# A change to a kernel

A Trainium2 kernel in raw Bass. Each change is traced through the code before it is run; then its result is given, and at the end why.

## The inputs

From the reference program:

~~~python
kernel_name = 'mk_decoder_postln_d1_seqx_r4_0bc2cd'
~~~

The reference program's inputs, by name, type and shape:

~~~text
x: float32 [32, 112, 256]
ctx_1024: float32 [32, 375, 256]
mask_BxS2_bf1: bool [32, 375]
L0_attn_W_in: float32 [256, 256]
L0_attn_Kx: float32 [128, 1, 3]
L0_attn_Kz: float32 [128, 1, 3]
L0_attn_W_xproj: float32 [32, 128]
L0_attn_W_dt: float32 [128, 16]
L0_attn_b_dt: float32 [128]
L0_attn_A_log: float32 [128, 8]
L0_attn_D: float32 [128]
L0_attn_W_out: float32 [256, 256]
L0_xattn_Wq: float32 [256, 1024]
L0_xattn_Wk: float32 [256, 1024]
L0_xattn_Wv: float32 [256, 1024]
L0_xattn_Wo: float32 [1024, 256]
L0_xattn_inv_temp: float32 [16]
L0_ffn_Wr: float32 [256, 8]
L0_ffn_br: float32 [8]
L0_ffn_W1: float32 [8, 256, 1024]
L0_ffn_b1: float32 [8, 1024]
L0_ffn_W2: float32 [8, 1024, 256]
L0_ffn_b2: float32 [8, 256]
~~~

## The kernel

This version passes the check below. Parts that the changes do not touch are left out, as marked.

~~~python
from contextlib import ExitStack
import concourse.bass as bass
from concourse import mybir
F32 = mybir.dt.float32
BF16 = mybir.dt.bfloat16
I32 = mybir.dt.int32
U8 = mybir.dt.uint8
ALU = mybir.AluOpType
ACT = mybir.ActivationFunctionType
AX_X = mybir.AxisListType.X
B, T, C = 32, 112, 256
S2 = 375
KC = C // 128
INNER, NSTATE, RANK, TAPS = 128, 8, 16, 3
# ... lines 15 to 20 stand in the diff
SC, NSC = 125, 3
TOPK = 32
E = 8
N = B * T
HID = 1024
HM = HID // 128
CAP = N * 2 // E
NT = CAP // 128
HALF = CAP // 2
CX = C + 2
TB = -(-KC * NT // 4)
NOWHERE = 1 << 20
SEL_STEP, VAL_STEP, COUNT_STEP = 14, 15, 19
GONE = -3e38
LN_EPS = 1e-5
CLIP_LO, CLIP_HI = 1e-4, 1.0
SOFTPLUS_CAP = 10.0
def wait_apart(eng, met, *waits):
    waits = [(sem, value if isinstance(value, int) else eng.to_reg(value)) for sem, value in waits]
    eng.wait_ge(met, 1)
    for sem, value in waits:
        eng.wait_ge(sem, value)
def decoder_kernel(nc, out, ins):
    ctx = ExitStack()
    with ctx:
        def sb(name, shape, dt=F32):
            return ctx.enter_context(nc.sbuf_tensor(name, shape, dt))
        xres = sb("xres", [T, B + 1, CX])
        ident_sb = sb("ident_sb", [128, 128])
        logits = sb("logits", [T, B, E])
# ... lines 51 to 62 stand in the diff
            return ctx.enter_context(nc.sbuf_tensor("m_" + name, shape, dt))
        def ps(name, shape, dt=F32):
            return ctx.enter_context(nc.psum_tensor("m_" + name, shape, dt))
        def sem(name):
# ... lines 67 to 92 stand in the diff
        mv = sb("mv", [T, GB, 2])
        veps = sb("veps", [T, GB])
# ... lines 95 to 309 stand in the diff
        def sb(name, shape, dt=F32):
            return ctx.enter_context(nc.sbuf_tensor("x_" + name, shape, dt))
        def ps(name, shape, dt=F32):
            return ctx.enter_context(nc.psum_tensor("x_" + name, shape, dt))
        def sem(name):
            return ctx.enter_context(nc.semaphore("x_" + name))
        wq = sb("wq", [128, KC, INNERX])
        wk = sb("wk", [128, KC, INNERX])
        wv = sb("wv", [128, KC, INNERX])
        wo = sb("wo", [128, PAIRS, C])
        wr = sb("wr", [128, KC, E])
        br_sb = sb("br_sb", [T, E])
# ... lines 322 to 326 left out
        xT = sb("xT_att", [128, KC, T])
# ... lines 328 to 342 left out
        summed = sb("summed_att", [T, C])
        stats = sb("stats_att", [T, 6])
        mv = sb("mv_att", [T, 2])
        veps = sb("veps_att", [T, 1])
        rstd = sb("rstd_att", [T, 1])
# ... lines 348 to 353 left out
        o_ps = ps("o_ps", [T, 2, 512])
        w_ps = ps("w_ps", [128, 2, 512])
        loaded = sem("att_loaded")
# ... lines 357 to 359 left out
        half_done = sem("att_half_done")
# ... lines 361 to 364 left out
        nmax_done, exp_done, kept_done, p_done = sem("nmax_done"), sem("exp_done"), sem("kept_done"), sem("p_done")
# ... lines 366 to 368 left out
        sum_done, stats_done, mv_done = sem("sum_done"), sem("stats_done_att"), sem("mv_done_att")
        veps_done, rstd_done, x2_done = sem("veps_done_att"), sem("rstd_done_att"), sem("x2_done")
        x2T_done, x2T_copied = sem("x2T_done"), sem("x2T_copied")
        stage_done, x2_kept = sem("stage_done"), sem("x2_kept")
        lg_done, lg_copied = sem("lg_done"), sem("lg_copied")
        LOADS = 16 * 9
        scale = float(DH) ** -0.5
        def run(eng, batch, lead_in, lead_out):
            lead_in((0, 0, 0))
            batch((0, 0, 0), (1, 0, 1), False, True)
            with eng.Fori(0, B // 2 - 1) as i:
                batch((2 * i + 1, i, 1), (2 * i + 2, i + 1, 0), True, True)
                batch((2 * i + 2, i + 1, 0), (2 * i + 3, i + 1, 1), True, True)
            batch((B - 1, B // 2 - 1, 1), (B, B // 2, 0), True, False)
            lead_out((B - 1, B // 2 - 1, 1))
        block = ctx.enter_context(nc.Block())
        @block.sync
        def _(sp):
            sp.dma_start(mask_u8[:], mask).then_inc(loaded, 16)
            sp.dma_start(wq[:], Wq.rearrange("(k p) e -> p k e", p=128)).then_inc(loaded, 16)
            sp.dma_start(temp[:], inv_temp.rearrange("(a h) -> a h", a=1).to_broadcast([128, H])).then_inc(loaded, 16)
            sp.dma_start(wk[:], Wk.rearrange("(k p) e -> p k e", p=128)).then_inc(loaded, 16)
            sp.dma_start(pick[:], mask_pick).then_inc(loaded, 16)
            sp.dma_start(wv[:], Wv.rearrange("(k p) e -> p k e", p=128)).then_inc(loaded, 16)
            sp.dma_start(wo[:], Wo.rearrange("(k p) e -> p k e", p=128)).then_inc(loaded, 16)
            sp.dma_start(wr[:], Wr.rearrange("(k p) e -> p k e", p=128)).then_inc(loaded, 16)
            sp.dma_start(br_sb[:], br.rearrange("(a h) -> a h", a=1).to_broadcast([T, E])).then_inc(loaded, 16)
            src = ctxT.rearrange("b (k p) s -> b p k s", p=128)
            for b in range(2):
                sp.dma_start(ctx_sb[b][:], src[b]).then_inc(ctx_loaded[b], 16)
            with sp.Fori(0, B // 2 - 1) as i:
                for p in range(2):
                    sp.wait_ge(loaded, LOADS)
                    sp.wait_ge(v_done, (2 * i + p) * PAIRS + PAIRS)
                    sp.dma_start(ctx_sb[p][:], src[bass.ds(2 * i + p + 2, 1)].rearrange("b p k s -> p (b k) s")).then_inc(
                        ctx_loaded[p], 16)
# ... lines 405 to 574 left out
        def _(act):
# ... lines 576 to 594 left out
            def prob_copy(b, p, hh):
                n, _, _ = b
# ... lines 597 to 601 left out
            def score_copy(b, p, hh):
                n, _, _ = b
# ... lines 604 to 608 left out
            def exps(b, p, hh):
                n, _, _ = b
                h = 2 * p + hh
                act.wait_ge(nmax_done, n * H + h + 1)
                if not (isinstance(n, int) and n == 0 and h < 4):
                    act.wait_ge(pT_done, n * H + (h - 3))
                act.activation(prob[:, h % 4, :], s_sb[:, h % 4, :], ACT.Exp, bias=nmax[:, h % 4:h % 4 + 1], scale=scale,
                               accum_out=full_sum[:, h:h + 1]).then_inc(exp_done, 1)
            def out_copy(b, half):
                n, _, _ = b
                act.wait_ge(oT_done, n * 2 + half + 1)
                if not (isinstance(n, int) and n == 0):
                    act.wait_ge(wo_done, n)
                act.activation(oT[:, 4 * half:4 * half + 4, :].rearrange("p q t -> p (q t)"), w_ps[:, 1, 0:4 * T],
                               ACT.Copy).then_inc(oT_copied, 1)
# ... lines 624 to 630 stand in the diff
            def lead_in(b):
                x_copy(0)
                for p in range(PAIRS):
                    keys_queries(b, p)
                    if p > 1:
                        values(b, p - 2)
                x_copy(1)
                score_copy(b, 0, 0)
# ... lines 639 to 691 left out
            def norm(n):
                pool.wait_ge(veps_done, n + 1)
                pool.tensor_tensor(rstd[:], veps[:], neghalf[:], ALU.pow).then_inc(rstd_done, 1)
# ... lines 695 to 744 left out
        def _(dve):
            def half_out(b, half, part):
                n, _, _ = b
# ... lines 748 to 764 left out
            def residual(b, part):
                n, _, _ = b
                xr = xres[:, bass.ds(n, 1), 0:C].rearrange("p b c -> p (b c)")
                if part == 0:
                    dve.wait_ge(wo_done, n + 1)
                    dve.tensor_tensor(summed[:], w_ps[0:T, 1, 0:C], xr, ALU.add).then_inc(sum_done, 1)
                if part == 1:
                    dve.wait_ge(sum_done, n + 1)
                    dve.bn_stats(stats[:], summed[:]).then_inc(stats_done, 1)
                if part == 2:
                    dve.wait_ge(wq_done, 1)
                    dve.wait_ge(stats_done, n + 1)
                    dve.bn_aggr(mv[:], stats[:]).then_inc(mv_done, 1)
                if part == 3:
                    dve.wait_ge(mv_done, n + 1)
# ... lines 780 to 787 stand in the diff
                dve.wait_ge(lg_done, n + 1)
                dve.tensor_tensor(logits[:, bass.ds(n, 1), :].rearrange("p b e -> p (b e)"), w_ps[0:T, 1, 0:E], br_sb[:],
                                  ALU.add).then_inc(lg_copied, 1)
            def before(b):
                return (b[0] - 1, None, None)
            def lead_in(b):
                dve.memset(v[:, :, :, DH:DH + 1], 1.0)
                dve.memset(mask_bias[:], 0.0).then_inc(masked, 1)
                dve.wait_ge(masked, 1)
                dve.wait_ge(loaded, LOADS)
                dve.tensor_scalar(mask_bias[0:B, :], mask_u8[:], 1.0, 1e30, ALU.subtract, ALU.mult).then_inc(masked, 1)
                for k in range(KC):
                    w = wq[:, k, :].rearrange("p (h d) -> p h d", h=H)
                    last = dve.tensor_tensor(w, w, temp[:].unsqueeze(2).to_broadcast([128, H, DH]), ALU.mult)
                last.then_inc(wq_done, 1)
            def batch(b, nb, has_prev, has_next):
                n = b[0]
                for j in range(PAIRS):
                    for r in range(TOPK // 8):
                        for hh in range(2):
                            h = 2 * j + hh
                            src = s_sb[:, h % 4, :] if r == 0 else work[:, hh, :]
# ... lines 810 to 842 left out
def expert_phase(nc, xres, logits, ident_sb, lower, W1, b1T, W2, b2, fin, xg, out):
    ctx = ExitStack()
    with ctx:
        def sb(name, shape, dt=F32):
            return ctx.enter_context(nc.sbuf_tensor("e_" + name, shape, dt))
        def ps(name, shape, dt=F32):
            return ctx.enter_context(nc.psum_tensor("e_" + name, shape, dt))
        def sem(name):
            return ctx.enter_context(nc.semaphore("e_" + name))
# ... lines 852 to 858 left out
        sel = sb("sel", [T, B, E], BF16)
# ... lines 860 to 878 left out
        ysum = sb("ysum_e", [128, 2, C])
        yrow = [sb(f"yrow{i}", [128, NT, C]) for i in range(2)]
        part = [sb(f"part{i}", [T, 2, GB, C]) for i in range(2)]
        stats = sb("stats_e", [T, GB, 6])
        mv = sb("mv_e", [T, GB, 2])
        veps = sb("veps_e", [T, GB])
        rstd = sb("rstd_e", [T, GB])
        neghalf = sb("neghalf_e", [T, GB])
        t_ps = ps("t_ps", [128, 2, 512])
        h_ps = ps("h_ps_e", [128, 4, 512])
        y_ps = ps("y_ps", [128, 2, 512])
# ... lines 890 to 892 left out
        exp_done = sem("gate_exp_done")
# ... lines 894 to 899 left out
        h_done, h_copied = sem("h_done_e"), sem("h_copied")
        y_done, y_added, y_scaled = sem("y_done_e"), sem("y_added"), sem("y_scaled")
# ... lines 902 to 904 left out
        stats_done, mv_done, veps_done, rstd_done = sem("stats_done_e"), sem("mv_done_e"), sem("veps_done_e"), sem("rstd_done_e")
        norm_done = sem("norm_done_e")
        o_sent = [sem(f"o_sent{i}") for i in range(2)]
        block = ctx.enter_context(nc.Block())
# ... lines 909 to 1058 left out
        def _(dve):
# ... lines 1060 to 1063 left out
            def step(ins):
                ins.then_inc(d, 1)
                n[0] += 1
                dve.wait_ge(d, n[0])
# ... lines 1068 to 1131 left out
            for g in range(GROUPS):
                pt = part[g % 2]
                xr = xres[:, g * GB:(g + 1) * GB, 0:C]
# ... lines 1135 to 1137 left out
                dve.tensor_tensor(pt[:, 0], pt[:, 0], xr, ALU.add).then_inc(add2_done, 1)
                dve.wait_ge(add2_done, g + 1)
                for b in range(GB):
                    last = dve.bn_stats(stats[:, b, :], pt[:, 0, b, :])
                last.then_inc(stats_done, 1)
                dve.wait_ge(stats_done, g + 1)
                for b in range(GB):
                    last = dve.bn_aggr(mv[:, b, :], stats[:, b, :])
                last.then_inc(mv_done, 1)
                dve.wait_ge(mv_done, g + 1)
                dve.tensor_scalar(veps[:], mv[:, :, 1], LN_EPS, None, ALU.add).then_inc(veps_done, 1)
                dve.wait_ge(rstd_done, g + 1)
# ... lines 1150 to 1175 stand in the diff
    from concourse import bacc
    from concourse.bass_utils import run_bass_kernel_spmd
    a = {k: np.asarray(v) for k, v in inputs.items()}
    tri = np.triu(np.ones((T, T)), 1)
# ... lines 1180 to 1188 stand in the diff
        "W_inT": a["L0_attn_W_in"].T,
        "Kx": a["L0_attn_Kx"],
        "Kz": a["L0_attn_Kz"],
        "W_xprojT": a["L0_attn_W_xproj"].T,
        "W_dtT": a["L0_attn_W_dt"].T,
        "b_dt": a["L0_attn_b_dt"],
        "A_log": a["L0_attn_A_log"],
        "D": a["L0_attn_D"],
        "W_outT": a["L0_attn_W_out"].T,
        "ctxT": a["ctx_1024"].transpose(0, 2, 1),
        "mask": a["mask_BxS2_bf1"].view(np.uint8),
# ... lines 1200 to 1216 left out
    feeds, ins = {}, {}
    for name, value in arrays.items():
        value = np.ascontiguousarray(value)
        feeds[f"in_{name}"] = value
        ins[name] = nc.dram_tensor(f"in_{name}", value.shape, mybir.dt.from_np(value.dtype), kind="ExternalInput").ap()
# ... lines 1222 to 1225 left out
~~~

## The check

Each version is built for the chip and then run in the instruction-level simulator with its race detector on. The run must end, and the outputs must be finite and agree with the reference within bounds. A version can fail by a data race, a semaphore race, a deadlock, NaN or inf, wrong values, a read of memory that it has not written, or a refusal by the build. The simulator fills memory that was never written with NaN and refuses most reads of bytes that still belong to an earlier tile.

## Change 1, to the kernel above

~~~diff
--- before.py
+++ after.py
@@ -15,6 +15,8 @@
 GB = 4
 GROUPS = B // GB
 GT = GB * T
+DT_AT, BC_AT, BC_ROWS = 32, (0, 64, 96), 112
+BLANK_ROWS = 8
 H, DH = 16, 64
 INNERX = H * DH
 PAIRS = H // 2
@@ -51,12 +53,11 @@
         fin = nc.dram_tensor("fin", [2 * N, C], F32).ap()
         xg = nc.dram_tensor("xg", [E * CAP, CX], F32).ap()
         state_space_phase(nc, xres, ident_sb, ins["xT"], ins["x"], ins["W_inT"], ins["Kx"], ins["Kz"], ins["W_xprojT"],
-                          ins["W_dtT"], ins["b_dt"], ins["A_log"], ins["D"], ins["W_outT"], ins["rows_sel"], ins["ident"])
-        clear_phase(nc, fin, xg)
+                          ins["W_dtT"], ins["b_dt"], ins["A_log"], ins["D"], ins["W_outT"], ins["rows_sel"], ins["ident"], fin, xg)
         attention_phase(nc, xres, logits, ident_sb, ins["ctxT"], ins["mask"], ins["mask_pick"], ins["Wq"], ins["Wk"], ins["Wv"],
                         ins["Wo"], ins["inv_temp"], ins["Wr"], ins["br"])
         expert_phase(nc, xres, logits, ident_sb, ins["lower"], ins["W1"], ins["b1T"], ins["W2"], ins["b2"], fin, xg, out)
-def state_space_phase(nc, xres, ident_sb, xT, x, W_inT, Kx, Kz, W_xprojT, W_dtT, b_dt, A_log, D, W_outT, rows_sel, ident):
+def state_space_phase(nc, xres, ident_sb, xT, x, W_inT, Kx, Kz, W_xprojT, W_dtT, b_dt, A_log, D, W_outT, rows_sel, ident, fin, xg):
     ctx = ExitStack()
     with ctx:
         def sb(name, shape, dt=F32):
@@ -67,26 +68,30 @@
             return ctx.enter_context(nc.semaphore("m_" + name))
         w_in = sb("w_in", [128, KC, 2 * INNER])
         w_xp = sb("w_xp", [INNER, RANK + 2 * NSTATE])
-        w_dt = sb("w_dt", [RANK, INNER])
+        w_rep = sb("w_rep", [INNER, BC_ROWS])
+        w_dt = sb("w_dt", [DT_AT + RANK, INNER])
         w_out = sb("w_out", [INNER, 2, C])
         taps = sb("taps", [INNER, 2, TAPS])
         bdt = sb("bdt", [INNER, 1])
         skip = sb("skip", [INNER, 1])
+        dskip = sb("dskip", [INNER, INNER])
         alog = sb("alog", [INNER, NSTATE])
         aneg = sb("aneg", [INNER, NSTATE])
-        atmp = sb("atmp", [INNER, 3, NSTATE])
-        sel = sb("sel", [2 * NSTATE, 2 * NSTATE, 128])
-        bc_sign = sb("bc_sign", [2 * NSTATE, 1])
-        xt = sb("xt", [128, KC, GT])
+        atmp = sb("atmp", [INNER, 2, NSTATE])
+        sel = sb("sel", [BC_ROWS, 2 * NSTATE, 128], BF16)
+        bc_sign = sb("bc_sign", [BC_ROWS, 1])
+        blank = sb("blank", [128, BLANK_ROWS, CX])
+        xt = [sb(f"xt{i}", [128, KC, GT]) for i in range(2)]
         pad = sb("pad", [INNER, 2, GB, T + 2])
         conv = sb("conv", [INNER, 2, GT])
-        xz = sb("xz", [INNER, 2, GT])
-        dt_sb = sb("dt_sb", [RANK, GT])
-        bc_sb = sb("bc_sb", [2 * NSTATE, GT])
+        xz = [sb(f"xz{i}", [INNER, 2, GT]) for i in range(2)]
+        dt_sb = sb("dt_sb", [DT_AT + RANK, GT])
+        bc = sb("bc", [BC_ROWS, GT])
+        bc_rest = sb("bc_rest", [BC_ROWS, GT])
+        bc_parts = [sb(f"bc_parts{i}", [BC_ROWS, GT], BF16) for i in range(2)]
         dl = sb("dl", [INNER, 4, GT])
-        decay = sb("decay", [INNER, NSTATE, GT])
+        decay = [sb(f"decay{i}", [INNER, NSTATE, GT]) for i in range(2)]
         drive = sb("drive", [INNER, NSTATE, GT])
-        ysum = sb("ysum", [INNER, GT])
         y = sb("y", [INNER, GT])
         stats = sb("stats", [T, GB, 6])
         summed = sb("summed", [T, GB, C])
@@ -95,215 +100,382 @@
         rstd = sb("rstd", [T, GB])
         neghalf = sb("neghalf", [T, GB])
         h_ps = ps("h_ps", [128, 2, 512])
-        p_ps = ps("p_ps", [128, 2, 512])
-        row_ps = ps("row_ps", [128, 4, 512])
+        p_ps = ps("p_ps", [128, 512])
+        row_ps = ps("row_ps", [128, 2, 512])
+        y_ps = ps("y_ps", [128, 512])
+        o_ps = ps("o_ps", [T, 2, 512])
         loaded = sem("weights_loaded")
-        x_loaded = sem("x_loaded")
-        ready = sem("setup_ready")
-        a_step = sem("a_step")
-        half_done = sem("half_done")
-        h_done = sem("h_done")
-        pad_done = sem("pad_done")
-        taps_done = sem("taps_done")
-        conv_done = sem("conv_done")
-        xz_done = sem("xz_done")
-        proj_done = sem("proj_done")
-        dtbc_done = sem("dtbc_done")
-        draw_done = sem("draw_done")
-        dcap_done = sem("dcap_done")
-        exp_done = sem("exp_done")
-        log_done = sem("log_done")
-        um_done = sem("um_done")
-        dfix_done = sem("dfix_done")
-        dsum_done = sem("dsum_done")
-        delta_done = sem("delta_done")
-        decay_done = sem("decay_done")
-        row_done = sem("row_done")
-        row_used = sem("row_used")
-        clip_done = sem("clip_done")
-        drive_done = sem("drive_done")
-        starts_done = sem("starts_done")
-        scan_done = sem("scan_done")
-        reduce_done = sem("reduce_done")
-        y_done = sem("y_done")
-        out_done = sem("out_done")
-        res_done = sem("res_done")
-        stats_done = sem("stats_done")
-        mv_done = sem("mv_done")
-        veps_done = sem("veps_done")
-        rstd_done = sem("rstd_done")
-        norm_done = sem("norm_done")
-        LOADS = 14
+        x_loaded = [sem(f"x_loaded{i}") for i in range(2)]
+        ready, a_step, half_done, set_done = sem("setup_ready"), sem("a_step"), sem("half_done"), sem("set_done")
+        blank_done, cleared = sem("blank_done"), sem("cleared")
+        h_done, pad_done, taps_done, conv_done = sem("h_done"), sem("pad_done"), sem("taps_done"), sem("conv_done")
+        xz_done, proj_done, bc_done, dt_done = sem("xz_done"), sem("proj_done"), sem("bc_done"), sem("dt_done")
+        part_done, rest_done, split_done = sem("part_done"), sem("rest_done"), sem("split_done")
+        draw_done, dcap_done, exp_done, log_done = sem("draw_done"), sem("dcap_done"), sem("exp_done"), sem("log_done")
+        um_done, dfix_done, dsum_done, delta_done = sem("um_done"), sem("dfix_done"), sem("dsum_done"), sem("delta_done")
+        decay_done, row_done, row_used = sem("decay_done"), sem("row_done"), sem("row_used")
+        clip_done, drive_done, starts_done, scan_done = sem("clip_done"), sem("drive_done"), sem("starts_done"), sem("scan_done")
+        ysum_done, y_done, out_done, res_done = sem("ysum_done"), sem("y_done"), sem("out_done"), sem("res_done")
+        stats_done, mv_done, veps_done = sem("stats_done"), sem("mv_done"), sem("veps_done")
+        rstd_done, norm_done = sem("rstd_done"), sem("norm_done")
+        LOADS = 16 * 11
+        NR = 2 * NSTATE
+        def run(eng, project, step, finish):
+            project((0, 0, 0))
+            step((0, 0, 0), (1, 0, 1))
+            with eng.Fori(0, GROUPS // 2 - 1) as i:
+                step((2 * i + 1, i, 1), (2 * i + 2, i + 1, 0))
+                step((2 * i + 2, i + 1, 0), (2 * i + 3, i + 1, 1))
+            step((GROUPS - 1, GROUPS // 2 - 1, 1), None)
+            finish((GROUPS - 1, GROUPS // 2 - 1, 1))
+        def is_first(k, below=1):
+            return isinstance(k, int) and k < below
         block = ctx.enter_context(nc.Block())
         @block.sync
         def _(sp):
+            def load(k, q):
+                xt_src = xT.rearrange("(k p) n -> p k n", p=128)
+                x_src = x.rearrange("b t c -> t b c")
+                if isinstance(k, int):
+                    sp.dma_start(xt[q][:], xt_src[:, :, k * GT:(k + 1) * GT]).then_inc(x_loaded[q], 16)
+                    sp.dma_start(xres[:, k * GB:(k + 1) * GB, 0:C], x_src[:, k * GB:(k + 1) * GB, :]).then_inc(x_loaded[q], 16)
+                else:
+                    sp.dma_start(xt[q][:], xt_src[:, :, bass.ds(k * GT, GT)]).then_inc(x_loaded[q], 16)
+                    sp.dma_start(xres[:, bass.ds(k * GB, GB), 0:C], x_src[:, bass.ds(k * GB, GB), :]).then_inc(x_loaded[q], 16)
             sp.dma_start(w_in[:], W_inT.rearrange("(k p) e -> p k e", p=128)).then_inc(loaded, 16)
-            sp.dma_start(w_xp[:], W_xprojT).then_inc(loaded, 16)
-            sp.dma_start(w_dt[:], W_dtT).then_inc(loaded, 16)
-            sp.dma_start(w_out[:], W_outT.rearrange("(k p) e -> p k e", p=128)).then_inc(loaded, 16)
+            load(0, 0)
             sp.dma_start(taps[:, 0, :], Kx.rearrange("c a k -> c (a k)")).then_inc(loaded, 16)
             sp.dma_start(taps[:, 1, :], Kz.rearrange("c a k -> c (a k)")).then_inc(loaded, 16)
+            sp.dma_start(w_xp[:], W_xprojT).then_inc(loaded, 16)
+            sp.dma_start(w_dt[DT_AT:DT_AT + RANK, :], W_dtT).then_inc(loaded, 16)
             sp.dma_start(bdt[:], b_dt.rearrange("(c a) -> c a", a=1)).then_inc(loaded, 16)
             sp.dma_start(skip[:], D.rearrange("(c a) -> c a", a=1)).then_inc(loaded, 16)
             sp.dma_start(alog[:], A_log).then_inc(loaded, 16)
+            sp.dma_start(ident_sb[:], ident).then_inc(loaded, 16)
             sp.dma_start(sel[:], rows_sel).then_inc(loaded, 16)
-            sp.dma_start(ident_sb[:], ident).then_inc(loaded, 16)
-            with sp.Fori(0, GROUPS) as g:
-                sp.wait_ge(loaded, 16 * 11)
-                sp.wait_ge(h_done, g)
-                sp.wait_ge(x_loaded, 32 * g)
-                sp.dma_start(xt[:], xT.rearrange("(k p) n -> p k n", p=128)[:, :, bass.ds(g * GT, GT)]).then_inc(x_loaded, 16)
-                sp.dma_start(xres[:, bass.ds(g * GB, GB), 0:C], x.rearrange("b t c -> t b c")[:, bass.ds(g * GB, GB), :]).then_inc(x_loaded, 16)
+            sp.dma_start(w_out[:], W_outT.rearrange("(k p) e -> p k e", p=128)).then_inc(loaded, 16)
+            load(1, 1)
+            sp.wait_ge(blank_done, 2)
+            n = 0
+            for i in range(E * CAP // (128 * BLANK_ROWS)):
+                sp.dma_start(xg.rearrange("(i p r) c -> i p r c", p=128, r=BLANK_ROWS)[i], blank[:]).then_inc(cleared, 16)
+                n += 1
+            for i in range(2 * N // (128 * BLANK_ROWS)):
+                sp.dma_start(fin.rearrange("(i p r) c -> i p r c", p=128, r=BLANK_ROWS)[i], blank[:, :, 0:C]).then_inc(cleared, 16)
+                n += 1
+            with sp.Fori(0, GROUPS // 2 - 1) as i:
+                for q in range(2):
+                    sp.wait_ge(loaded, LOADS)
+                    sp.wait_ge(h_done, 2 * i + q + 1)
+                    load(2 * i + q + 2, q)
+            sp.wait_ge(cleared, 16 * n)
         @block.tensor
         def _(pe):
-            pe.wait_ge(loaded, 16 * 11)
-            with pe.Fori(0, GROUPS) as g:
-                pe.wait_ge(x_loaded, 32 * (g + 1))
-                pe.wait_ge(dcap_done, g)
+            def h_product(k, half_k, q):
+                pe.wait_ge(x_loaded[q], 32 * (half_k + 1))
+                if not is_first(k):
+                    pe.wait_ge(pad_done, 2 * k)
+                    pe.wait_ge(dcap_done, k)
                 for half in range(2):
-                    for k in range(KC):
-                        mm = pe.matmul(h_ps[:, half, 0:GT], w_in[:, k, half * INNER:(half + 1) * INNER], xt[:, k, :],
-                                       start=(k == 0), stop=(k == KC - 1))
+                    for c in range(KC):
+                        mm = pe.matmul(h_ps[:, half, 0:GT], w_in[:, c, half * INNER:(half + 1) * INNER], xt[q][:, c, :],
+                                       start=(c == 0), stop=(c == KC - 1))
                 mm.then_inc(h_done, 1)
-                pe.wait_ge(xz_done, g + 1)
-                pe.wait_ge(res_done, g)
-                pe.matmul(p_ps[0:RANK, 0, 0:GT], w_xp[:, 0:RANK], xz[:, 0, :], start=True, stop=True)
-                pe.matmul(p_ps[0:2 * NSTATE, 1, 0:GT], w_xp[:, RANK:], xz[:, 0, :], start=True, stop=True).then_inc(proj_done, 1)
-                pe.wait_ge(dtbc_done, g + 1)
-                pe.matmul(h_ps[:, 0, 0:GT], w_dt[:], dt_sb[:], start=True, stop=True).then_inc(draw_done, 1)
-                for r in range(2 * NSTATE):
-                    n = g * (2 * NSTATE) + (r - 4)
-                    if r >= 4:
-                        pe.wait_ge(row_used, n + 1)
-                    else:
-                        pe.wait_ge(row_used, g * (2 * NSTATE))
-                    pe.matmul(row_ps[:, r % 4, 0:GT], sel[:, r, :], bc_sb[:], start=True, stop=True).then_inc(row_done, 1)
-                pe.wait_ge(y_done, g + 1)
+            def low_rank(k, q):
+                pe.wait_ge(xz_done, 2 * k + 1)
+                if not is_first(k):
+                    pe.wait_ge(dt_done, k)
+                pe.matmul(p_ps[0:BC_ROWS, 0:GT], w_rep[:], xz[q][:, 0, :], start=True, stop=True).then_inc(proj_done, 1)
+            def raw_delta(k):
+                pe.wait_ge(dt_done, k + 1)
+                pe.matmul(h_ps[:, 0, 0:GT], w_dt[DT_AT:DT_AT + RANK, :], dt_sb[DT_AT:DT_AT + RANK, :],
+                          start=True, stop=True).then_inc(draw_done, 1)
+            def row(k, q, r):
+                if not (is_first(k) and r < 2):
+                    pe.wait_ge(row_used, k * NR + (r - 1))
+                pe.matmul(row_ps[:, r % 2, 0:GT], sel[:, r, :], bc_parts[q][:], start=True, stop=True).then_inc(row_done, 1)
+            def out_product(k, q):
+                pe.wait_ge(y_done, k + 1)
+                if not is_first(k):
+                    pe.wait_ge(res_done, k)
                 for b in range(GB):
                     at = slice((b % 2) * C, (b % 2 + 1) * C)
-                    pe.matmul(p_ps[0:T, b // 2, at], y[:, b * T:(b + 1) * T], w_out[:, 0, :], start=True, stop=False)
-                    mm = pe.matmul(p_ps[0:T, b // 2, at], xz[:, 1, b * T:(b + 1) * T], w_out[:, 1, :], start=False, stop=True)
+                    pe.matmul(o_ps[:, b // 2, at], y[:, b * T:(b + 1) * T], w_out[:, 0, :], start=True, stop=False)
+                    mm = pe.matmul(o_ps[:, b // 2, at], xz[q][:, 1, b * T:(b + 1) * T], w_out[:, 1, :], start=False, stop=True)
                 mm.then_inc(out_done, 1)
+            def project(a):
+                k, half_k, q = a
+                pe.wait_ge(loaded, LOADS)
+                h_product(k, half_k, q)
+                pe.wait_ge(ready, 1)
+                low_rank(k, q)
+                raw_delta(k)
+            def step(a, nx):
+                k, _, q = a
+                pe.wait_ge(split_done, k + 1)
+                row(k, q, 0)
+                row(k, q, 1)
+                if nx:
+                    h_product(*nx)
+                for r in range(2, NSTATE):
+                    row(k, q, r)
+                if not is_first(k):
+                    out_product(k - 1, 1 - q)
+                row(k, q, NSTATE)
+                row(k, q, NSTATE + 1)
+                if nx:
+                    low_rank(nx[0], nx[2])
+                    raw_delta(nx[0])
+                if not is_first(k):
+                    pe.wait_ge(y_done, k)
+                pe.matmul(y_ps[:, 0:GT], dskip[:], xz[q][:, 0, :], start=True, stop=False)
+                for s in range(NSTATE):
+                    pe.wait_ge(row_used, k * NR + NSTATE + s + 1)
+                    mm = pe.matmul(y_ps[:, 0:GT], ident_sb[:], drive[:, s, :], start=False, stop=(s == NSTATE - 1))
+                    if s + 2 < NSTATE:
+                        row(k, q, NSTATE + s + 2)
+                mm.then_inc(ysum_done, 1)
+            def finish(a):
+                out_product(a[0], a[2])
+            run(pe, project, step, finish)
         @block.scalar
         def _(act):
-            act.wait_ge(loaded, 16 * 11)
-            act.activation(atmp[:, 0, :], alog[:], ACT.Abs).then_inc(a_step, 1)
-            act.wait_ge(a_step, 1)
-            act.activation(atmp[:, 0, :], atmp[:, 0, :], ACT.Exp, scale=-1.0).then_inc(a_step, 1)
-            act.wait_ge(a_step, 2)
-            act.activation(atmp[:, 0, :], atmp[:, 0, :], ACT.Ln, bias=1.0).then_inc(a_step, 1)
-            act.wait_ge(ready, 1)
-            with act.Fori(0, GROUPS) as g:
-                act.wait_ge(h_done, g + 1)
-                act.wait_ge(conv_done, 2 * g)
+            def pad_copy(k):
+                act.wait_ge(h_done, k + 1)
+                if not is_first(k):
+                    act.wait_ge(conv_done, 2 * k)
                 for half in range(2):
                     act.activation(pad[:, half, :, 1:T + 1], h_ps[:, half, 0:GT].rearrange("p (b t) -> p b t", b=GB),
                                    ACT.Copy).then_inc(pad_done, 1)
-                act.wait_ge(out_done, g)
+            def silu(k, q):
+                if not is_first(k, 2):
+                    act.wait_ge(out_done, k - 1)
                 for half in range(2):
-                    act.wait_ge(conv_done, 2 * g + half + 1)
-                    act.activation(xz[:, half, :], conv[:, half, :], ACT.Silu).then_inc(xz_done, 1) if half else \
-                        act.activation(xz[:, half, :], conv[:, half, :], ACT.Silu)
-                act.wait_ge(proj_done, g + 1)
-                act.activation(bc_sb[:], p_ps[0:2 * NSTATE, 1, 0:GT], ACT.Tanh, scale=bc_sign[:, 0:1])
-                act.activation(dt_sb[:], p_ps[0:RANK, 0, 0:GT], ACT.Copy).then_inc(dtbc_done, 1)
-                act.wait_ge(dcap_done, g + 1)
+                    act.wait_ge(conv_done, 2 * k + half + 1)
+                    act.activation(xz[q][:, half, :], conv[:, half, :], ACT.Silu).then_inc(xz_done, 1)
+            def low_rank(k):
+                act.wait_ge(proj_done, k + 1)
+                if not is_first(k):
+                    act.wait_ge(split_done, k)
+                act.activation(bc[:], p_ps[0:BC_ROWS, 0:GT], ACT.Tanh, scale=bc_sign[:, 0:1]).then_inc(bc_done, 1)
+                act.activation(dt_sb[DT_AT:DT_AT + RANK, :], p_ps[DT_AT:DT_AT + RANK, 0:GT], ACT.Copy).then_inc(dt_done, 1)
+            def soft(k):
+                act.wait_ge(dcap_done, k + 1)
                 act.activation(dl[:, 1, :], dl[:, 0, :], ACT.Exp).then_inc(exp_done, 1)
-                act.wait_ge(exp_done, g + 1)
+                act.wait_ge(exp_done, k + 1)
                 act.activation(dl[:, 2, :], dl[:, 1, :], ACT.Ln, bias=1.0).then_inc(log_done, 1)
-                act.wait_ge(delta_done, g + 1)
+            def decays(k, q):
+                act.wait_ge(delta_done, k + 1)
+                if not is_first(k, 2):
+                    act.wait_ge(scan_done, k - 1)
                 for s in range(NSTATE):
-                    last = act.activation(decay[:, s, :], dl[:, 0, :], ACT.Exp, scale=aneg[:, s:s + 1])
+                    last = act.activation(decay[q][:, s, :], dl[:, 0, :], ACT.Exp, scale=aneg[:, s:s + 1])
                 last.then_inc(decay_done, 1)
+            def y_copy(k):
+                act.wait_ge(ysum_done, k + 1)
+                if not is_first(k):
+                    act.wait_ge(out_done, k)
+                act.activation(y[:], y_ps[:, 0:GT], ACT.Copy).then_inc(y_done, 1)
+            def project(a):
+                k, _, q = a
+                act.wait_ge(loaded, LOADS)
+                act.activation(atmp[:, 0, :], alog[:], ACT.Abs).then_inc(a_step, 1)
+                act.wait_ge(a_step, 1)
+                act.activation(atmp[:, 0, :], atmp[:, 0, :], ACT.Exp, scale=-1.0).then_inc(a_step, 1)
+                act.wait_ge(a_step, 2)
+                act.activation(atmp[:, 0, :], atmp[:, 0, :], ACT.Ln, bias=1.0).then_inc(a_step, 1)
+                act.wait_ge(set_done, 1)
+                pad_copy(k)
+                silu(k, q)
+                act.wait_ge(ready, 1)
+                low_rank(k)
+                soft(k)
+                decays(k, q)
+            def step(a, nx):
+                k, _, q = a
+                if not is_first(k):
+                    y_copy(k - 1)
+                if nx:
+                    pad_copy(nx[0])
+                    silu(nx[0], nx[2])
+                    low_rank(nx[0])
+                    soft(nx[0])
+                    decays(nx[0], nx[2])
+            def finish(a):
+                y_copy(a[0])
+            run(act, project, step, finish)
         @block.gpsimd
         def _(pool):
             pool.memset(neghalf[:], -0.5).then_inc(half_done, 1)
             pool.wait_ge(half_done, 1)
-            with pool.Fori(0, GROUPS) as g:
-                pool.wait_ge(veps_done, g + 1)
+            def split(k, q):
+                mid, low = BC_AT[1], BC_AT[2]
+                waits = [(bc_done, k + 1)]
+                if not is_first(k, 2):
+                    waits.append((row_done, (k - 1) * NR))
+                wait_apart(pool, half_done, *waits)
+                pool.tensor_copy(bc_parts[q][:], bc[:]).then_inc(part_done, 1)
+                pool.wait_ge(part_done, 2 * k + 1)
+                pool.tensor_tensor(bc_rest[mid:, :], bc[mid:, :], bc_parts[q][mid:, :], ALU.subtract).then_inc(rest_done, 1)
+                wait_apart(pool, half_done, (rest_done, 2 * k + 1))
+                pool.tensor_copy(bc_parts[q][mid:, :], bc_rest[mid:, :]).then_inc(part_done, 1)
+                pool.wait_ge(part_done, 2 * k + 2)
+                pool.tensor_tensor(bc_rest[low:, :], bc_rest[low:, :], bc_parts[q][low:, :], ALU.subtract).then_inc(rest_done, 1)
+                wait_apart(pool, half_done, (rest_done, 2 * k + 2))
+                pool.tensor_copy(bc_parts[q][low:, :], bc_rest[low:, :]).then_inc(split_done, 1)
+            def power(k):
+                pool.wait_ge(veps_done, k + 1)
                 pool.tensor_tensor(rstd[:], veps[:], neghalf[:], ALU.pow).then_inc(rstd_done, 1)
+            def project(a):
+                split(a[0], a[2])
+            def step(a, nx):
+                if not is_first(a[0]):
+                    power(a[0] - 1)
+                if nx:
+                    split(nx[0], nx[2])
+            def finish(a):
+                power(a[0])
+            run(pool, project, step, finish)
         @block.vector
         def _(dve):
-            dve.memset(pad[:], 0.0)
-            dve.memset(xres[:, B, :], 0.0)
-            dve.memset(bc_sign[:], 1.0).then_inc(starts_done, 1)
-            dve.wait_ge(starts_done, 1)
-            dve.memset(bc_sign[0:NSTATE, :], -1.0)
-            dve.wait_ge(a_step, 3)
-            dve.wait_ge(loaded, 16 * 11)
-            dve.scalar_tensor_tensor(atmp[:, 1, :], alog[:], 0.0, atmp[:, 0, :], ALU.max, ALU.add).then_inc(starts_done, 1)
-            dve.wait_ge(starts_done, 2)
-            dve.tensor_scalar(aneg[:], atmp[:, 1, :], 1e-4, -1.0, ALU.add, ALU.mult).then_inc(ready, 1)
-            with dve.Fori(0, GROUPS) as g:
+            def convolve(k):
                 for tap in range(TAPS):
                     for half in range(2):
                         src = pad[:, half, :, tap:tap + T]
                         dst = conv[:, half, :].rearrange("p (b t) -> p b t", b=GB)
-                        k = taps[:, half, tap:tap + 1]
+                        w = taps[:, half, tap:tap + 1]
                         if tap == 0:
-                            dve.wait_ge(pad_done, 2 * g + half + 1)
-                            dve.tensor_scalar(dst, src, k, None, ALU.mult).then_inc(taps_done, 1)
+                            dve.wait_ge(pad_done, 2 * k + half + 1)
+                            if not is_first(k):
+                                dve.wait_ge(xz_done, 2 * k + (half - 1))
+                            dve.tensor_scalar(dst, src, w, None, ALU.mult).then_inc(taps_done, 1)
                         else:
-                            dve.wait_ge(taps_done, g * 4 + (tap - 1) * 2 + half + 1)
-                            dve.scalar_tensor_tensor(dst, src, k, dst, ALU.mult, ALU.add).then_inc(
+                            dve.wait_ge(taps_done, k * 4 + (tap - 1) * 2 + half + 1)
+                            dve.scalar_tensor_tensor(dst, src, w, dst, ALU.mult, ALU.add).then_inc(
                                 taps_done if tap == 1 else conv_done, 1)
-                dve.wait_ge(draw_done, g + 1)
-                dve.wait_ge(decay_done, g)
-                dve.tensor_scalar(dl[:, 0, :], h_ps[:, 0, 0:GT], bdt[:, 0:1], SOFTPLUS_CAP, ALU.add, ALU.min).then_inc(dcap_done, 1)
-                dve.wait_ge(exp_done, g + 1)
-                dve.tensor_scalar(dl[:, 3, :], dl[:, 1, :], 1.0, -1.0, ALU.add, ALU.add).then_inc(um_done, 1)
-                dve.wait_ge(um_done, g + 1)
-                dve.tensor_tensor(dl[:, 3, :], dl[:, 1, :], dl[:, 3, :], ALU.subtract).then_inc(dfix_done, 1)
-                dve.wait_ge(dfix_done, g + 1)
-                dve.wait_ge(log_done, g + 1)
-                dve.tensor_tensor(dl[:, 3, :], dl[:, 2, :], dl[:, 3, :], ALU.add).then_inc(dsum_done, 1)
-                dve.wait_ge(dsum_done, g + 1)
-                dve.tensor_scalar(dl[:, 0, :], dl[:, 3, :], CLIP_LO, CLIP_HI, ALU.max, ALU.min).then_inc(delta_done, 1)
+            def delta(k, part):
+                if part == 0:
+                    dve.wait_ge(draw_done, k + 1)
+                    if not is_first(k):
+                        dve.wait_ge(decay_done, k)
+                    dve.tensor_scalar(dl[:, 0, :], h_ps[:, 0, 0:GT], bdt[:, 0:1], SOFTPLUS_CAP, ALU.add, ALU.min).then_inc(dcap_done, 1)
+                if part == 1:
+                    dve.wait_ge(exp_done, k + 1)
+                    dve.tensor_scalar(dl[:, 3, :], dl[:, 1, :], 1.0, -1.0, ALU.add, ALU.add).then_inc(um_done, 1)
+                if part == 2:
+                    dve.wait_ge(um_done, k + 1)
+                    dve.tensor_tensor(dl[:, 3, :], dl[:, 1, :], dl[:, 3, :], ALU.subtract).then_inc(dfix_done, 1)
+                if part == 3:
+                    dve.wait_ge(dfix_done, k + 1)
+                    dve.wait_ge(log_done, k + 1)
+                    dve.tensor_tensor(dl[:, 3, :], dl[:, 2, :], dl[:, 3, :], ALU.add).then_inc(dsum_done, 1)
+                if part == 4:
+                    dve.wait_ge(dsum_done, k + 1)
+                    dve.tensor_scalar(dl[:, 0, :], dl[:, 3, :], CLIP_LO, CLIP_HI, ALU.max, ALU.min).then_inc(delta_done, 1)
+            def norm(k, part):
+                if part == 0:
+                    dve.wait_ge(out_done, k + 1)
+                    for h in range(2):
+                        if isinstance(k, int):
+                            xr = xres[:, k * GB + 2 * h:k * GB + 2 * h + 2, 0:C]
+                        else:
+                            xr = xres[:, bass.ds(k * GB + 2 * h, 2), 0:C]
+                        last = dve.tensor_tensor(summed[:, 2 * h:2 * h + 2, :], o_ps[:, h, :].rearrange("p (b c) -> p b c", b=2),
+                                                 xr, ALU.add)
+                    last.then_inc(res_done, 1)
+                if part == 1:
+                    dve.wait_ge(res_done, k + 1)
+                    for b in range(GB):
+                        last = dve.bn_stats(stats[:, b, :], summed[:, b, :])
+                    last.then_inc(stats_done, 1)
+                if part == 2:
+                    wait_apart(dve, ready, (stats_done, k + 1))
+                    for b in range(GB):
+                        last = dve.bn_aggr(mv[:, b, :], stats[:, b, :])
+                    last.then_inc(mv_done, 1)
+                if part == 3:
+                    dve.wait_ge(mv_done, k + 1)
+                    dve.tensor_scalar(veps[:], mv[:, :, 1], LN_EPS, None, ALU.add).then_inc(veps_done, 1)
+                if part == 4:
+                    dve.wait_ge(rstd_done, k + 1)
+                    for b in range(GB):
+                        if isinstance(k, int):
+                            xr = xres[:, k * GB + b, 0:C]
+                        else:
+                            xr = xres[:, bass.ds(k * GB + b, 1), 0:C].rearrange("p b c -> p (b c)")
+                        last = dve.tensor_scalar(xr, summed[:, b, :], mv[:, b, 0:1], rstd[:, b:b + 1], ALU.subtract, ALU.mult)
+                    last.then_inc(norm_done, 1)
+            def project(a):
+                k, _, q = a
+                dve.memset(pad[:], 0.0).then_inc(set_done, 1)
+                dve.memset(blank[:], 0.0).then_inc(blank_done, 1)
+                dve.memset(xres[:, B, :], 0.0)
+                dve.memset(w_rep[:], 0.0)
+                dve.memset(bc_sign[:], 1.0).then_inc(set_done, 1)
+                dve.wait_ge(blank_done, 1)
+                dve.memset(blank[:, :, C + 1:CX].bitcast(I32), NOWHERE).then_inc(blank_done, 1)
+                dve.wait_ge(set_done, 2)
+                dve.wait_ge(loaded, LOADS)
+                for at in BC_AT:
+                    dve.memset(bc_sign[at:at + NSTATE, :], -1.0)
+                    dve.tensor_copy(w_rep[:, at:at + NR], w_xp[:, RANK:])
+                dve.tensor_copy(w_rep[:, DT_AT:DT_AT + RANK], w_xp[:, 0:RANK])
+                dve.tensor_scalar(dskip[:], ident_sb[:], skip[:, 0:1], None, ALU.mult)
+                dve.wait_ge(a_step, 3)
+                dve.scalar_tensor_tensor(atmp[:, 1, :], alog[:], 0.0, atmp[:, 0, :], ALU.max, ALU.add).then_inc(set_done, 1)
+                dve.wait_ge(set_done, 3)
+                dve.tensor_scalar(aneg[:], atmp[:, 1, :], 1e-4, -1.0, ALU.add, ALU.mult).then_inc(ready, 1)
+                convolve(k)
+                for part in range(5):
+                    delta(k, part)
+            def step(a, nx):
+                k, _, q = a
+                dve.wait_ge(decay_done, k + 1)
+                dve.tensor_scalar(decay[q][:], decay[q][:], CLIP_LO, CLIP_HI, ALU.max, ALU.min).then_inc(clip_done, 1)
                 for s in range(NSTATE):
-                    dve.wait_ge(row_done, g * (2 * NSTATE) + s + 1)
-                    dve.tensor_tensor(drive[:, s, :], row_ps[:, s % 4, 0:GT], xz[:, 0, :], ALU.mult).then_inc(row_used, 1)
-                dve.wait_ge(decay_done, g + 1)
-                dve.tensor_scalar(decay[:], decay[:], CLIP_LO, CLIP_HI, ALU.max, ALU.min).then_inc(clip_done, 1)
-                dve.wait_ge(clip_done, g + 1)
-                dve.wait_ge(row_used, g * (2 * NSTATE) + NSTATE)
-                dve.scalar_tensor_tensor(drive[:], decay[:], 1.0, drive[:], ALU.subtract, ALU.mult).then_inc(drive_done, 1)
-                dve.wait_ge(drive_done, g + 1)
-                dve.memset(decay[:].rearrange("p s (b t) -> p s b t", b=GB)[:, :, :, 0:1], 0.0).then_inc(starts_done, 1)
-                dve.wait_ge(starts_done, g + 3)
-                dve.tensor_tensor_scan(drive[:].rearrange("p s t -> p (s t)"), decay[:].rearrange("p s t -> p (s t)"),
+                    dve.wait_ge(row_done, k * NR + s + 1)
+                    if s == 0 and not is_first(k):
+                        dve.wait_ge(ysum_done, k)
+                    dve.tensor_tensor(drive[:, s, :], row_ps[:, s % 2, 0:GT], xz[q][:, 0, :], ALU.mult).then_inc(row_used, 1)
+                if nx:
+                    convolve(nx[0])
+                if not is_first(k):
+                    norm(k - 1, 0)
+                dve.wait_ge(clip_done, k + 1)
+                dve.wait_ge(row_used, k * NR + NSTATE)
+                dve.scalar_tensor_tensor(drive[:], decay[q][:], 1.0, drive[:], ALU.subtract, ALU.mult).then_inc(drive_done, 1)
+                if not is_first(k):
+                    norm(k - 1, 1)
+                dve.wait_ge(drive_done, k + 1)
+                dve.memset(decay[q][:].rearrange("p s (b t) -> p s b t", b=GB)[:, :, :, 0:1], 0.0).then_inc(starts_done, 1)
+                if not is_first(k):
+                    norm(k - 1, 2)
+                if nx:
+                    delta(nx[0], 0)
+                dve.wait_ge(starts_done, k + 1)
+                dve.tensor_tensor_scan(drive[:].rearrange("p s t -> p (s t)"), decay[q][:].rearrange("p s t -> p (s t)"),
                                        drive[:].rearrange("p s t -> p (s t)"), 0.0, ALU.mult, ALU.add).then_inc(scan_done, 1)
-                dve.wait_ge(scan_done, g + 1)
+                if not is_first(k):
+                    norm(k - 1, 3)
+                if nx:
+                    delta(nx[0], 1)
+                    delta(nx[0], 2)
                 for s in range(NSTATE):
-                    dve.wait_ge(row_done, g * (2 * NSTATE) + NSTATE + s + 1)
-                    dve.tensor_tensor(drive[:, s, :], row_ps[:, s % 4, 0:GT], drive[:, s, :], ALU.mult).then_inc(row_used, 1)
-                dve.wait_ge(row_used, (g + 1) * (2 * NSTATE))
-                dve.tensor_reduce(ysum[:], drive[:].rearrange("p s t -> p t s"), AX_X, ALU.add).then_inc(reduce_done, 1)
-                dve.wait_ge(reduce_done, g + 1)
-                dve.scalar_tensor_tensor(y[:], xz[:, 0, :], skip[:, 0:1], ysum[:], ALU.mult, ALU.add).then_inc(y_done, 1)
-                dve.wait_ge(out_done, g + 1)
-                dve.wait_ge(x_loaded, 32 * (g + 1))
-                for h in range(2):
-                    xr = xres[:, bass.ds(g * GB + 2 * h, 2), 0:C]
-                    last = dve.tensor_tensor(summed[:, 2 * h:2 * h + 2, :], p_ps[0:T, h, :].rearrange("p (b c) -> p b c", b=2),
-                                             xr, ALU.add)
-                last.then_inc(res_done, 1)
-                dve.wait_ge(res_done, g + 1)
-                for b in range(GB):
-                    last = dve.bn_stats(stats[:, b, :], summed[:, b, :])
-                last.then_inc(stats_done, 1)
-                dve.wait_ge(ready, 1)
-                dve.wait_ge(stats_done, g + 1)
-                for b in range(GB):
-                    last = dve.bn_aggr(mv[:, b, :], stats[:, b, :])
-                last.then_inc(mv_done, 1)
-                dve.wait_ge(mv_done, g + 1)
-                dve.tensor_scalar(veps[:], mv[:, :, 1], LN_EPS, None, ALU.add).then_inc(veps_done, 1)
-                dve.wait_ge(rstd_done, g + 1)
-                for b in range(GB):
-                    xr = xres[:, bass.ds(g * GB + b, 1), 0:C].rearrange("p b c -> p (b c)")
-                    last = dve.tensor_scalar(xr, summed[:, b, :], mv[:, b, 0:1], rstd[:, b:b + 1], ALU.subtract, ALU.mult)
-                last.then_inc(norm_done, 1)
-            dve.wait_ge(norm_done, GROUPS)
+                    dve.wait_ge(row_done, k * NR + NSTATE + s + 1)
+                    if s == 0:
+                        dve.wait_ge(scan_done, k + 1)
+                    dve.tensor_tensor(drive[:, s, :], row_ps[:, s % 2, 0:GT], drive[:, s, :], ALU.mult).then_inc(row_used, 1)
+                    if s == 2 and nx:
+                        delta(nx[0], 3)
+                    if s == 3 and nx:
+                        delta(nx[0], 4)
+                if not is_first(k):
+                    norm(k - 1, 4)
+            def finish(a):
+                for part in range(5):
+                    norm(a[0], part)
+                dve.wait_ge(norm_done, GROUPS)
+            run(dve, project, step, finish)
 def attention_phase(nc, xres, logits, ident_sb, ctxT, mask, mask_pick, Wq, Wk, Wv, Wo, inv_temp, Wr, br):
     ctx = ExitStack()
     with ctx:
@@ -624,7 +796,6 @@
             def x2_copy(b):
                 n, _, _ = b
                 act.wait_ge(x2T_done, n + 1)
-                act.wait_ge(lg_done, n)
                 act.activation(x2T[:].rearrange("p k t -> p (k t)"), w_ps[:, 1, 0:KC * T], ACT.Copy).then_inc(x2T_copied, 1)
             def before(b):
                 return (b[0] - 1, None, None)
@@ -780,8 +951,6 @@
                     dve.tensor_scalar(veps[:], mv[:, 1:2], LN_EPS, None, ALU.add).then_inc(veps_done, 1)
                 if part == 4:
                     dve.wait_ge(rstd_done, n + 1)
-                    dve.wait_ge(x2T_done, n)
-                    dve.wait_ge(x2_kept, n)
                     dve.tensor_scalar(x2[:], summed[:], mv[:, 0:1], rstd[:, 0:1], ALU.subtract, ALU.mult).then_inc(x2_done, 1)
             def logit_copy(b):
                 n, _, _ = b
@@ -1150,26 +1319,6 @@
                 for b in range(GB):
                     last = dve.tensor_scalar(pt[:, 0, b, :], pt[:, 0, b, :], mv[:, b, 0:1], rstd[:, b:b + 1], ALU.subtract, ALU.mult)
                 last.then_inc(norm_done, 1)
-def clear_phase(nc, fin, xg):
-    R = 8
-    with nc.sbuf_tensor("blank", [128, R, CX], F32) as blank, nc.semaphore("blank_done") as blank_done, \
-            nc.semaphore("cleared") as cleared, nc.Block() as block:
-        @block.vector
-        def _(dve):
-            dve.memset(blank[:], 0.0).then_inc(blank_done, 1)
-            dve.wait_ge(blank_done, 1)
-            dve.memset(blank[:, :, C + 1:CX].bitcast(I32), NOWHERE).then_inc(blank_done, 1)
-        @block.sync
-        def _(sp):
-            sp.wait_ge(blank_done, 2)
-            n = 0
-            for i in range(E * CAP // (128 * R)):
-                sp.dma_start(xg.rearrange("(i p r) c -> i p r c", p=128, r=R)[i], blank[:]).then_inc(cleared, 16)
-                n += 1
-            for i in range(2 * N // (128 * R)):
-                sp.dma_start(fin.rearrange("(i p r) c -> i p r c", p=128, r=R)[i], blank[:, :, 0:C]).then_inc(cleared, 16)
-                n += 1
-            sp.wait_ge(cleared, 16 * n)
 def kernel(**inputs):
     import ml_dtypes
     import numpy as np
@@ -1180,9 +1329,10 @@
     pick_rows = np.zeros((128, B, T), ml_dtypes.bfloat16)
     for b in range(B):
         pick_rows[b, b] = 1
-    spread = np.zeros((2 * NSTATE, 2 * NSTATE, 128), np.float32)
-    for r in range(2 * NSTATE):
-        spread[r, r] = 1
+    spread = np.zeros((BC_ROWS, 2 * NSTATE, 128), ml_dtypes.bfloat16)
+    for at in BC_AT:
+        for r in range(2 * NSTATE):
+            spread[at + r, r] = 1
     arrays = {
         "x": a["x"],
         "xT": a["x"].reshape(N, C).T,
~~~

### Trace

1. Hunks in order.
- Constants: `DT_AT=32`, `BC_AT=(0,64,96)`, `BC_ROWS=112`, `BLANK_ROWS=8`.
- Caller: `clear_phase` call dropped; `fin`, `xg` passed in.
- Buffers: `w_rep`, `dskip`, `blank`, `bc`, `bc_rest`, bf16 `sel` and `bc_parts`; doubled `xt`, `xz`, `decay`.
- PSUM `h_ps` 2, `p_ps` 1, `row_ps` 2, `y_ps` 1, `o_ps` 2 banks; new semaphores; PE, ACT, Pool and DVE pipelined through `run`.
- Attention: ACT `lg_done` wait removed; DVE `x2T_done` and `x2_kept` waits removed.
- `clear_phase` deleted; host `spread` becomes bf16 [112,16,128].

2. Space. PSUM 2+1+2+1+2 = 8 banks. SBUF per partition, GT=448 (1792 B): `xres` 34056, `decay` 28672, `drive` 14336, `blank` 8256, `xt`, `xz`, `dl` 7168 each; everything else is under 40 KB. The total is under 150 KB, which fits.

3. Load semaphores. `loaded` receives w_in, two taps, w_xp, w_dt, bdt, skip, alog, ident, sel, w_out: 11 DMAs, matching `LOADS = 16 * 11`. In the loop, `load(2*i+q+2, q)` waits `h_done >= 2*i+q+1`. For i=0, q=0 that is `h_product(0)`, which came after `x_loaded[0] >= 32`. So new increments follow the wait they could confuse, and `xt[0]` is free. The last trip i=2 loads groups 6 and 7, and PE waits 32*(3+1)=128. `norm(k,0)` reads `xres` behind `out_done`, which follows PE's `x_loaded` wait.

4. `set_done`. ACT waits `set_done >= 1`, incremented by the `pad` memset and later by the `bc_sign` memset on the same DVE queue. The Trainium skill (PSUM — Partial Sum Buffer) gives the VectorE queue as strict FIFO, so value 1 belongs to the `pad` memset. `dve.wait_ge(set_done, 2)` follows the `w_rep` and `bc_sign` memsets before their partial rewrites. `ready` is the last setup instruction and gates PE `low_rank` (`w_rep`, later `dskip`) and ACT (`bc_sign`, `aneg`). In `convolve(0)` the `pad` borders are ordered through `pad_done`.

5. `h_ps`. `h_product(k)` waits `pad_done >= 2k` and `dcap_done >= k`. `raw_delta(k)` writes bank 0 after `dt_done >= k+1`, which ACT issues after `pad_copy(k)`, and `low_rank(k)` waits `xz_done >= 2k+1` ← `conv_done` ← `pad_done`. Both readers are finished.

6. Can the pipeline deadlock? Step k=1, nx=2.
- PE: rows 0,1 need `row_used >= 15,16`, given in step 0. `h_product(2)` needs `pad_done 4` and `dcap_done 2`; `delta(1,0)` ran in DVE step 0. Rows 2..7 need `row_used` 17..22.
- DVE: s=0 needs `ysum_done 1` from PE step 0. Then `convolve(2)` needs `pad_done 5`.
- ACT: `y_copy(0)` needs `ysum_done 1`; `pad_copy(2)` needs `h_done 3`, `conv_done 4`. `silu(2,0)` needs `out_done >= 1`, from `out_product(0)`, which PE issues after row 7 and which needs only `y_done 1`.
- PE rows 8,9 need `row_used` 23,24, given before `convolve`. `low_rank(2)` needs `xz_done 5`.
- DVE `delta(2,0)` needs `draw_done 3` ← `dt_done 3` ← ACT `low_rank(2)`, needing `split_done 2` from Pool step 0.
- After the scan, `delta(2,1)` needs `exp_done 3`; ACT `soft(2)` needs only `dcap_done 3`.
- ACT `decays(2)` waits `delta_done 3`, given at s==3, which needs rows 8..11; PE issues row 10 after `row_used 25`. No cycle.
- `norm(0,4)` needs `rstd_done 1`; Pool `power(0)` comes first in step 1 and needs `veps_done 1` from `norm(0,3)`. `split(2)` follows and is needed only in step 2, by PE and by ACT `low_rank(3)`.
Step 7 and `finish`: ACT `y_copy(7)` waits `ysum_done 8`, `out_done 7`; `out_product(7)` waits `y_done 8`, `res_done 7`. Every wait is reachable.

7. Double buffers.
- `xz[q]` rewritten by `silu(k)` after `out_done >= k-1`. Readers of group k-2: `out_product(k-2)`, the `low_rank` and `dskip` matmuls (before `ysum_done` → `y_done` → `out_product`), and the DVE drive multiply (through `row_used`). All precede it.
- `conv`: `xz_done >= 2k+half-1`; k=1 gives 1 and 2, the two silus of group 0.
- `decay[q]`: `scan_done >= k-1` covers the scan of k-2, its last reader.
- `bc_parts[q]`: `row_done >= (k-1)*16` covers all rows of k-2.
- `bc`: `split_done >= k`. `p_ps`: `dt_done >= k`, the later ACT read. `dt_sb` rewrite follows `proj_done`, later on PE than `raw_delta(k-1)`, and ACT `soft(k-1)` waited `dcap_done` ← `draw_done`.
- `y`, `y_ps`, `o_ps`: `out_done`, `y_done`, `res_done` close each.

8. `drive` and `dl`. The s==0 wait on `ysum_done >= k` covers the PE reads. The scan waits `starts_done`, itself after `drive_done`. `dl[:,0]` in `delta(k,4)` follows `log_done` ← `exp_done`. `dl[:,1]` rewritten in `soft(k)` after `dcap_done k+1`, issued later on DVE than the `dsum_done` wait of k-1. `dl[:,3]` rewrite at `delta(k,1)` follows `exp_done k+1` ← `dcap_done` ← `decay_done k` ← `delta_done k`. `summed` rewrite in `norm(k,0)` versus the read in `norm(k-1,4)`: same queue, with the clip and several waited DVE steps between, among them `convolve`'s `taps_done` waits. In the last step and in `finish` these are absent: `norm(6,4)` ends step 7, and `norm(7,0)` writes `summed` next with only `out_done >= 8`. That chain (`ysum_done 8` ← `row_used 128`) is incremented before `norm(6,4)`. The pair is a write after a read on one engine in queue order; the Trainium skill (VectorE: DVE Perf Modes) names only read-after-write as unsafe there, and does not say how the detector treats this case. It remains a possible race.

9. Operands. Start partitions 32, 64, 96 are quadrant-aligned; `bc[64:]` spans 48 partitions, `bc[96:]` 16. Both matmul operands of `raw_delta` start at 32; `row` has bf16 on both sides. Pool touches SBUF only, and each dependent Pool step has a wait. `bc` is fully written: unused `w_rep` columns are zero, rows 32..47 hold a finite tanh that `sel` multiplies by zero. `bc_rest` is written from 64 up before it is read.

10. Values. Rows 0..15 carry bf16(bc), rows 64..79 bf16 of the remainder, rows 96..111 the second remainder (step 3 leaves bf16(rest) in `bc_parts[96:]`, subtracted next). The three sum to near fp32. `y_ps` = diag(skip)·x + Σ drive, as before.

11. Attention removals. ACT `x2_copy(n)` rewrites `x2T`, read by logit matmul n-1. `x2T_done >= n+1` comes from PE writes into `w_ps[:,1]`, the bank that the logit matmul n-1 wrote and `logit_copy` read; PE must follow `lg_copied` there, which implies `lg_done >= n`. For `x2`: `rstd_done n+1` ← `wo_done n+1`, a PE write to the same bank later than the transpose n-1, covering `x2T_done`. The incrementer of `x2_kept` is left out, so whether `x2_kept >= n` is implied cannot be settled from printed lines. On the printed chain only Pool's `norm(n)` could carry it; a whole batch separates the accesses but gives no order.

12. Weighing. The rewritten phase shows no deadlock, illegal operand or wrong value. Two possible races remain: `summed` in `finish`, closed only by DVE queue order, and `x2` without `x2_kept`, where the ordering is unprinted. Neither is certain from the printed lines. The riskiest new access in the rewrite is `silu`'s rewrite of `xz[q]`, closed by `act.wait_ge(out_done, k - 1)`. The forecast is a pass, with a data race as the main alternative.

Verdict before the run: it passes the check (chance of passing: 57 in 100).

### Result

The version failed with a data race.

~~~text
RaceCondition: Single-core race (core 0)
WRITE(m_summed) without proper synchronization with prior op READ(m_summed) which is DVE instruction #366, but this WRITE is only synchronized with DVE instructions through #365.
Prior Instruction I-1320 : DVE TensorScalarPtr wait:S[m_rstd_done]>=7 out=[dt.float32@xres_set+6192:[[8514, 112], [1, 256]]] in=[dt.float32@m_summed_set:[[1024, 112], [1, 256]], dt.float32@m_mv_set:[[8, 112], [1, 1]], dt.float32@m_rstd_set:[[4, 112], [1, 1]]] op0=AluOpType.subtract reverse0=False op1=AluOpType.mult reverse1=False apply_transpose=False is_tensor_scalar_addr=False is_scalar_tensor_tensor=False is_tensor_tensor_scan=False negate_second_output=False 
Current Instruction I-1325 : DVE TensorTensor wait:S[m_out_done]>=8 out=[dt.float32@m_summed_set:[[1024, 112], [1, 512]]] in=[dt.float32@m_o_ps_set:[[1024, 112], [1, 512]], dt.float32@xres_set+7224:[[8514, 112], [258, 2], [1, 256]]] op=AluOpType.add 
~~~

## Trying a fix

Step 8 of the trace found this fault. Read #366, I-1320 with `m_rstd_done` >= 7, is `norm(6, 4)`; the write I-1325 with `m_out_done` >= 8 is `norm(7, 0)`. The repair makes `norm(k, 0)` wait for `norm_done >= k`, which also covers `mv` and `rstd`.

~~~diff
--- before.py
+++ after.py
@@ -375,4 +375,6 @@
             def norm(k, part):
                 if part == 0:
+                    if not is_first(k):
+                        dve.wait_ge(norm_done, k)
                     dve.wait_ge(out_done, k + 1)
                     for h in range(2):
~~~

Each `norm(k - 1, 4)` raises `norm_done` once, on its last instruction, and is issued before `norm(k, 0)` on DVE, so the wait is reachable, its count is k, and the next increment comes only after it. No memory is added. The main remaining risk is the attention rewrite of `x2` without the `x2_kept` wait, whose order rests on left-out lines and which the first race may have hidden. Chance of passing: 72 in 100.

The patched version passed the check.

The run confirms that a wait for `norm_done` closes the reported race and that no second fault showed; it does not prove the removed `x2_kept` wait redundant, and the patched version was not run on a chip. The patch adds the order that the detector found missing. A wait in `finish` alone would also do, since inside the steps other waits already order `summed`.

## Why change 1 failed

The deciding rule comes from the message: for the detector, queue order on DVE does not order a write after a read; a wait or an explicit drain must reach past the read. Before the change, the next group's `taps_done` waits lay between the two accesses of `summed`. Whether this overwrite can pass the read on a chip is unsettled; it was not run there.

The trace in hindsight. Step 8 found the pair and traced its chain correctly, then left it: "It remains a possible race." Step 12 demoted it: "closed only by DVE queue order" and "Neither is certain from the printed lines." The assumption was that queue order might satisfy the detector. The missing chain is missing on every schedule, so it outranked a pass. The printed code shows same-engine accesses ordered by semaphores even without a read-after-write: `dve.wait_ge(blank_done, 1)` between two memsets of `blank`, and `dve.wait_ge(drive_done, k + 1)` before the memset that overwrites part of `decay[q]` after its read.

Step 8 also says that the separating waits are absent "In the last step and in `finish`". In step 7 the `row_done` waits still cover `norm(6, 0)`, because they rest on `row_used` increments later than `norm(5, 4)`; only `finish` was open. Step 12 ranked `silu`'s rewrite of `xz[q]` as the riskiest new access; its lines are unchanged in the patched version. The second suspicion, `x2` without `x2_kept`, is also unchanged there, so the check does not object to it.

To carry over. When a raw Bass loop is software-pipelined, check the seam between the last step and the epilogue: two stages that had waits between them inside the loop become neighbours on one engine. A buffer that compute on VectorE, ScalarE or GpSimd rewrites there needs a wait that reaches past its last read on that engine, or an explicit drain, since the race detector does not count queue order alone between such instructions.
